# A change to a kernel

A Trainium2 kernel in raw Bass. Each change is traced through the code before it is run; then its result is given, and at the end why.

## The inputs

From the reference program:

~~~python
kernel_name = 'mk_conv_attn_hybrid_d2_conv_nchw128_r2_bd0cf8'
~~~

The reference program's inputs, by name, type and shape:

~~~text
x: float32 [16, 64, 56, 56]
L0_conv_w2: float32 [64, 64, 1, 3]
L0_conv_p6w: float32 [1, 64, 7, 1]
L0_conv_w7: float32 [64, 1, 1, 5]
L0_conv_w8: float32 [64, 1, 5, 5]
L0_conv_p9w: float32 [1, 1, 7, 64]
L1_attn_mask: bool [4, 2048]
L1_attn_wq_w: float32 [1024, 64]
L1_attn_wq_b: float32 [1024]
L1_attn_wk_w: float32 [1024, 64]
L1_attn_wk_b: float32 [1024]
L1_attn_wv_w: float32 [1024, 64]
L1_attn_wv_b: float32 [1024]
L1_attn_dense_w: float32 [64, 1024]
L1_attn_dense_b: float32 [64]
L1_ffn_gate_w: float32 [32, 64]
L1_ffn_gate_b: float32 [32]
L1_ffn_weight1: float32 [32, 65, 256]
L1_ffn_weight2: float32 [32, 257, 64]
~~~

## The kernel

This version passes the check below. Parts that the changes do not touch are left out, as marked.

~~~python
import math
import concourse.bass as bass
from concourse import mybir
from contextlib import ExitStack
F32, F16, BF16 = mybir.dt.float32, mybir.dt.float16, mybir.dt.bfloat16
ALU = mybir.AluOpType
ACT = mybir.ActivationFunctionType
AX = mybir.AxisListType
P = 128
IMAGES, C, H, W = 16, 64, 56, 56
S = H * W
PAIRS = IMAGES // 2
HEADS = 16
FEAT = HEADS * C
# ... lines 15 to 21 left out
GROUPS = [(g, min(GROUP, TILES - g)) for g in range(0, TILES, GROUP)]
NG = len(GROUPS)
SUB = PIX // 2
COLGROUP = 8
# ... lines 26 to 31 left out
COLS = SPLIT + 6
HALFP = 2 * H
COLGROUPS = [(g, min(COLGROUP, COLS - g)) for g in range(0, COLS, COLGROUP)]
# ... lines 35 to 38 left out
TAPS = [(8, k) for k in range(25)] + [(7, k) for k in (0, 1, 3, 4)]
POOL_UNITS = 2
POOL_PIECES = 25 * POOL_UNITS
DVE_PIECES = 25 * (NG - POOL_UNITS)
PIECES = DVE_PIECES + (len(TAPS) - 25) * NG
YT_TILES = [None, None, 0, 1]
SUM_TILES = [None, None, 0, 4]
STD_TILE = 8
SCALE_TILES = [None, None, 9, 10]
SPLIT_TILES = [None, None, 11, 12]
UTS_TILES = [None, 2, 13, 15]
DIAGONALS = 8
HALVES = (slice(0, C), slice(C, P))
# ... lines 52 to 58 stand in the diff
DEN_LAG, SUM_LAG, RECIP_LAG, RB_LAG, OUT_LAG, PARTS_LAG, FOLD_LAG = 4, 5, 6, 8, 9, 13, 18
FOLD_SLOTS = {8 * n + FOLD_LAG: n for n in range(NPIX)}
FRONT_SLOTS = {SLOTS + 1 + n: n for n in range(NPIX)}
LN2_SLOTS = {27: 0, 43: 1, 59: 2, 67: 3}
ALL_SLOTS = 68
BACK = 4
LN_EPS, GN_EPS, DEN_EPS = 1e-5, 1e-5, 1e-5
CONV_PARTS = [((2 * g * ROWS, (2 * g + 1) * ROWS), ROWS) for g in range(NG - 1)]
CONV_PARTS += [((H - ROWS, H - ROWS // 2), ROWS // 2)]
def slot_of_step(j, lag):
# ... lines 69 to 76 left out
    def at(self, pair, n):
        return self.sem, pair * (self.per * self.unit) + (self.setup + n) * self.unit
    def after(self, n):
        return self.sem, (self.setup + PAIRS * self.per + n) * self.unit
def program(nc, x, w2, p6w, w7, w8, p9w, wq_w, wq_b, wk_w, wk_b, wv_w, wv_b, dense_w, dense_b,
# ... lines 82 to 84 left out
    with ctx:
# ... lines 86 to 97 left out
        QSIZE = NCHUNK * PIX
# ... lines 99 to 102 left out
        E = region[:, QSIZE:QSIZE + 2 * FEAT].rearrange("p (b f) -> p b f", b=2)
# ... lines 104 to 154 left out
        BS = sb("BS", [P, NPIX, 6])
        MV = sb("MV", [P, 8])
        ST = sb("ST", [P, 2, 4, 2 * GROUP])
        MX = sb("MX", [C, 12])
        ps = {a: ctx.enter_context(nc.psum_tensor(f"ps_{a}", [P, 512 * (2 if a in "ABC" else 1)], F32))
              for a in "ABCDE"}
        turn = [0]
        def misc():
            turn[0] += 1
# ... lines 164 to 179 stand in the diff
                uses += [(("kp", k), "AB"[k % 2])]
                uses += [(("yt", YT_TILES.index(k)), "C")] if k in YT_TILES else []
# ... lines 182 to 189 stand in the diff
                uses += [(("qp", *divmod(j, 4)), "AB"[j % 2])] if j < SLOTS else []
                uses += [(("fold", FOLD_SLOTS[j]), "E")] if j in FOLD_SLOTS else []
                uses += [(("yt2", LN2_SLOTS[j]), "A")] if j in LN2_SLOTS else []
                uses += [(("rb", *divmod(j - RB_LAG, 4)), "C")] if 0 <= j - RB_LAG < SLOTS else []
                uses += [(("dsum", (j - SUM_LAG) // 4), "E")] if slot_of_step(j, SUM_LAG) else []
# ... lines 195 to 200 stand in the diff
                           else back_uses(True))
        final_uses = [("hid", "A")] + [(("eo", g), "BC"[g % 2]) for g in range(2)]
# ... lines 203 to 209 stand in the diff
        for span, uses in spans.items():
            base[span] = dict(count)
            for key, a in uses:
                count[a] += 1
                order[span, key] = (a, count[a] - base[span][a])
            if span == "loop":
                per_pair = {a: count[a] - base[span][a] for a in "ABCDE"}
                count = {a: base[span][a] + (PAIRS - 1) * per_pair[a] for a in "ABCDE"}
        filled_s = {a: signal(f"ps_{a}_filled") for a in "ABCDE"}
        emptied_s = {a: signal(f"ps_{a}_emptied") for a in "ABCDE"}
        spare = {a: int(a in "DE") for a in "ABCDE"}
        class Here:
            def __init__(self, span, pair=0):
                self.span, self.pair = span, pair
            def value(self, a, n):
                if self.span == "loop":
                    return self.pair * per_pair[a] + (base["loop"][a] + n)
                return base[self.span][a] + n
            def area(self, key):
                return ps[order[self.span, key][0]]
            def room(self, key):
                a, n = order[self.span, key]
                return emptied_s[a].sem, self.value(a, n - 1 + spare[a])
            def filled(self, key):
                a, n = order[self.span, key]
                return filled_s[a].sem, self.value(a, n)
            def emptied(self, key):
                a, n = order[self.span, key]
                return emptied_s[a].sem, self.value(a, n + spare[a])
            def all_emptied(self, keys):
                return list({order[self.span, k][0]: self.emptied(k) for k in keys}.values())
            def all_before(self, which="ABC"):
                return [(emptied_s[a].sem, self.value(a, spare[a])) for a in which]
            def fill(self, key):
                return filled_s[order[self.span, key][0]].sem, 1
            def empty(self, key):
                return emptied_s[order[self.span, key][0]].sem, 1
# ... lines 247 to 250 left out
        def passed(eng):
            eng.sem_inc(waits_passed.sem, 1)
# ... lines 253 to 262 left out
        taps_done = signal("taps_done", PIECES, setup=FIRST_PIECES - PIECES)
        ln1_sums = signal("ln1_sums", NG)
        ln1_std = signal("ln1_std", NG)
        ln2_sums = signal("ln2_sums", NG)
        ln2_std = signal("ln2_std", NG)
        un1_ready = signal("un1_ready", NG)
        un2_ready = signal("un2_ready", NG)
        u_high = signal("u_high", NG)
        u_split = signal("u_split", NG)
# ... lines 272 to 279 left out
        t_stored = signal("t_stored", 1, unit=16)
# ... lines 281 to 327 left out
        def _(sp):
# ... lines 329 to 351 left out
            def pair_of_images(here):
                pair = here.pair
                for w in here.all_before():
                    sp.wait_ge(*w)
                    passed(sp)
                if here.span == "loop":
# ... lines 358 to 360 left out
                sp.wait_ge(*here.emptied(("fold", NPIX - 1)))
                passed(sp)
                if here.span == "loop":
                    sp.dma_start(t_keep[bass.ds(pair * P, P), :], Y[:, :]).then_inc(t_stored.sem, 16)
                    sp.wait_ge(*w_ready.at(pair, 1))
                    sp.dma_start(w_keep[bass.ds(pair * C, C), :], EW).then_inc(w_stored.sem, 16)
            with sp.Fori(0, PAIRS - 1) as pair:
                pair_of_images(Here("loop", pair))
            pair_of_images(Here("last", PAIRS - 1))
            end = Here("final")
            def last_load(k):
# ... lines 372 to 374 left out
                if k == BACK:
                    sp.wait_ge(*end.emptied("hid"))
                sp.dma_start(LW[b], w_keep[q * C:(q + 1) * C, :]).then_inc(last_w[b - 1].sem, 16)
            sp.wait_ge(*t_stored.at(PAIRS - 1, 0))
            sp.wait_ge(*w_stored.at(PAIRS - 1, 0))
            last_load(1)
            for w in Here("last").all_emptied([("lg", n) for n in range(NPIX)]):
# ... lines 382 to 385 left out
            sp.wait_ge(*Here("last").emptied("pool"))
# ... lines 387 to 392 left out
            for w in end.all_emptied([("eo", 0), ("eo", 1)]):
# ... lines 394 to 403 left out
            for k in range(PAIRS):
                b, n = last_buffer(k)
                q = LAST_ORDER[k]
                for w in end.all_emptied([("add", k, n) for n in range(NPIX)]):
                    sp.wait_ge(*w)
                sp.dma_start(out_v[q * P:(q + 1) * P, :], LT[b]).then_inc(last_out[b].sem, 16)
                if 2 <= k < PAIRS - BACK + 1:
                    last, turns = last_buffer(k - 1)
                    sp.wait_ge(*last_out[last].after(turns))
# ... lines 413 to 416 left out
        def _(pool):
# ... lines 418 to 430 left out
            def pair_of_images(here):
# ... lines 432 to 444 left out
                def tap_sum(m):
                    cut = slice(m % POOL_UNITS * 2 * PIX, (m % POOL_UNITS + 1) * 2 * PIX)
                    if m >= POOL_UNITS:
                        pool.wait_ge(*pool_taps.at(pair + 1, m - POOL_UNITS + 1))
                        passed(pool)
# ... lines 450 to 452 left out
                def split(s):
# ... lines 454 to 456 left out
                    passed(pool)
# ... lines 458 to 463 left out
                    passed(pool)
# ... lines 465 to 470 left out
                    passed(pool)
                for j in range(SLOTS + POOL_LAG):
                    if slot_of_step(j, RECIP_LAG + 1):
                        split((j - RECIP_LAG - 1) // 4)
                    if here.span == "loop" and POOL_LAG <= j < POOL_LAG + POOL_PIECES:
                        tap_sum(j - POOL_LAG)
            with pool.Fori(0, PAIRS - 1) as pair:
                pair_of_images(Here("loop", pair))
            pair_of_images(Here("last", PAIRS - 1))
            pool.wait_ge(*Here("last").emptied("pool"))
            pool.memset(OD, 0.0).then_inc(od_zeroed.sem, 1)
        @block.scalar
        def _(act):
            act.wait_ge(*zeroed.first(1))
            act.wait_ge(*loaded.first(1))
            def group_norm(here):
                act.wait_ge(*here.filled("gvar"))
                act.activation(MV[:, 6:7], here.area("gvar")[:, 0:1], ACT.Sqrt, bias=EPS[:, 0:1])\
                    .then_inc(*here.empty("gvar"))
# ... lines 490 to 496 left out
            def tokens(here, which, g):
                key, (t, m) = ({1: "yt", 2: "yt2"}[which], g), GROUPS[g]
                act.wait_ge(*here.filled(key))
                src = here.area(key)[:, 0:m * P].rearrange("p (t c) -> p t c", c=P)
                full = m if g < NG - 1 else m - 1
                ins = act.activation(UT[which][:, t:t + full, :], src[:, 0:full], ACT.Copy)
                if full < m:
                    ins = act.activation(UT[which][0:LAST, t + full, :], src[0:LAST, full], ACT.Copy)
                ins.then_inc(*here.empty(key))
# ... lines 506 to 515 left out
            def split_tokens(here, g):
                for i in range(2):
                    key, (t, m) = ("uts", i, g), GROUPS[g]
                    n = min(S - t * P, m * P)
                    act.wait_ge(*here.filled(key))
                    act.activation(UTS[i][:, t * P:t * P + n], here.area(key)[:, 0:512].bitcast(F16)[:, 0:n],
                                   ACT.Copy).then_inc(*here.empty(key))
            def routing_weights(here):
                for g in range(2):
                    key, m = ("wt", g), (16 if g == 0 else TILES - 16)
                    act.wait_ge(*here.filled(key))
                    src = here.area(key)[:, 0:m * C].rearrange("p (t e) -> p t e", e=C)
                    full = m if g == 0 else m - 1
                    ins = act.activation(WT[:, 16 * g:16 * g + full, :], src[:, 0:full], ACT.Copy)
# ... lines 530 to 551 stand in the diff
                    .then_inc(exp_ready.sem, 1)
                act.wait_ge(*l2_ready.at(here.pair, 1))
                act.activation(L2, L2, ACT.Exp, bias=MX[:, 8:9]).then_inc(exp_ready.sem, 1)
            def tap_product(here, pair, m):
                g, k = m % POOL_UNITS, m // POOL_UNITS
                if m == 0:
                    act.wait_ge(*g_ready.at(pair, 1))
                if m >= 3:
                    act.wait_ge(*pool_taps.at(pair, m - 2))
                act.activation(PRODUCT[m % 3].rearrange("p (h w) -> p h w", w=W),
# ... lines 562 to 570 left out
            def pair_of_images(here):
                pair = here.pair
                for k in range(KTILES):
                    r = tile_rows(k % TILES)
                    act.wait_ge(*here.filled(("kp", k)))
                    act.activation(E[0:r, k % 2], here.area(("kp", k))[0:r, :], ACT.Exp,
                                   bias=NEG1[0:r, 0:1]).then_inc(e_ready.sem, 1)
                    if k in YT_TILES:
                        tokens(here, 1, YT_TILES.index(k))
                    if k == STD_TILE:
                        for g in (2, 3):
                            deviations(ln1_sums, ln1_std, pair, g)
                    if k in SPLIT_TILES:
                        high_part(pair, SPLIT_TILES.index(k))
                    if k in UTS_TILES:
                        split_tokens(here, UTS_TILES.index(k))
                    if k == VAR_TILE and here.span == "loop":
# ... lines 588 to 591 left out
                for j in range(ALL_SLOTS):
                    if j < SLOTS:
                        key = ("qp", *divmod(j, 4))
                        act.wait_ge(*here.filled(key))
                        act.activation(EQ[:, j % 2], here.area(key)[:, :]
                                       .rearrange("p (c n) -> p c n", c=2)[:, :, 0:PIX],
                                       ACT.Exp, bias=NEG1[:, 0:1]).then_inc(eq_ready.sem, 1)
                    if here.span == "loop" and PRODUCT_SLOT <= j < PRODUCT_SLOT + POOL_PIECES:
                        tap_product(here, pair + 1, j - PRODUCT_SLOT)
                    if j in LN2_SLOTS:
                        tokens(here, 2, LN2_SLOTS[j])
                    if j - 5 in LN2_SLOTS:
# ... lines 604 to 609 stand in the diff
                    act.wait_ge(*here.filled(key))
                    act.activation(U2[:, t * P:t * P + n], here.area(key)[:, 0:n], ACT.Copy)\
                        .then_inc(*here.empty(key))
                for n in range(NPIX):
                    key = ("lg", n)
                    act.wait_ge(*here.filled(key))
                    act.activation(LG[:, n * PIX:(n + 1) * PIX], here.area(key)[0:C, 0:PIX], ACT.Identity,
                                   bias=GBC[:, 0:1]).then_inc(*here.empty(key))
                if here.span == "loop":
                    back(here, pair + 1, True)
                else:
                    shares(here)
                    routing_weights(here)
            start = Here("setup")
# ... lines 624 to 629 stand in the diff
            pair_of_images(Here("last", PAIRS - 1))
            end = Here("final")
            act.wait_ge(*end.filled("hid"))
            act.activation(HID, end.area("hid")[:, :].rearrange("p (a e b) -> p a e b", a=2, b=IMAGES),
                           ACT.Gelu).then_inc(*end.empty("hid"))
        @block.vector
        def _(dve):
            links = [0]
            now = [vstep.first]
            def link(ins):
# ... lines 640 to 703 left out
            def group_norm(pair, n):
# ... lines 705 to 707 left out
                if n == NPIX - 1:
                    dve.wait_ge(*stats.at(pair, NPIX))
                    passed(dve)
                    dve.bn_aggr(out=MV[:, 0:2], in_=BS[:, :, :]).then_inc(gn_mean.sem, 1)
            def group_norm_variance(here):
                dve.wait_ge(*here.filled("gmean"))
                link(dve.tensor_copy(MV[:, 2:3], here.area("gmean")[:, 0:1]))
                link(dve.tensor_tensor(out=MV[:, 3:4], in0=MV[:, 0:1], in1=MV[:, 2:3], op=ALU.subtract))
                link(dve.tensor_tensor(out=MV[:, 4:5], in0=MV[:, 3:4], in1=MV[:, 3:4], op=ALU.mult))
                dve.tensor_tensor(out=MV[:, 5:6], in0=MV[:, 4:5], in1=MV[:, 1:2], op=ALU.add)\
                    .then_inc(*here.empty("gmean"))
            def group_norm_apply(here):
                dve.wait_ge(*here.emptied("gvar"))
# ... lines 721 to 724 left out
            def depthwise(here, pair, count, limit=PIECES):
                first = here.span == "setup"
                end = min(piece[0] + count, FIRST_PIECES if first else limit)
                for m in range(piece[0], end):
                    if first:
                        (which, k), g = FIRST_TAPS[m // NG], m % NG
                        if m >= NG:
                            dve.wait_ge(*taps_done.first(m - NG + 1))
                    elif m < DVE_PIECES:
                        which, k, g = 8, m // (NG - POOL_UNITS), POOL_UNITS + m % (NG - POOL_UNITS)
                        if m >= NG - POOL_UNITS:
                            dve.wait_ge(*taps_done.at(pair, m - (NG - POOL_UNITS) + 1))
                    else:
                        (which, k), g = TAPS[25 + (m - DVE_PIECES) // NG], (m - DVE_PIECES) % NG
                        if m == DVE_PIECES:
                            dve.wait_ge(*pool_taps.at(pair, POOL_PIECES))
                        if m >= DVE_PIECES + NG or g >= POOL_UNITS:
                            dve.wait_ge(*taps_done.at(pair, m - NG + 1))
                    if m == 0:
                        dve.wait_ge(*g_ready.at(pair, 1))
                    row = 2 * g * ROWS
                    rows = min(2 * ROWS, H - row)
                    if which == 8:
                        window, w = g_window(row + 2 * (k // 5), 2 * (k % 5) - 4, rows), W8C
                    else:
                        window, w = T2[:, row + 3:row + rows + 3, k:k + W], W7C
                        if k == 0:
                            for at in here.all_emptied([("t2", n) for n in range(2 * g, min(2 * g + 2, NPIX))]):
                                dve.wait_ge(*at)
                    chunk = X[:, row * W:(row + rows) * W].rearrange("p (h w) -> p h w", w=W)
                    dve.scalar_tensor_tensor(out=chunk, in0=window, scalar=w[:, k:k + 1], in1=chunk,
                                             op0=ALU.mult, op1=ALU.add).then_inc(taps_done.sem, 1)
                piece[0] = end
            def taps(here):
                dve.wait_ge(*here.filled("t3"))
                t3 = here.area("t3")[:, 0:4 * C].rearrange("p (i c) -> p i c", i=4)
                link(dve.tensor_copy(OS[:, 0, 0:3 * C], here.area("t3")[:, C:4 * C]))
                for i in range(4):
                    k = 3 - i
                    ins = dve.scalar_tensor_tensor(out=L10[:, k, :], in0=t3[:, i, :], scalar=P6[:, k:k + 1],
                                                   in1=P9T[:, k, :], op0=ALU.mult, op1=ALU.mult)
                link(ins)
                dve.tensor_tensor(out=L10[:, 3, :], in0=L10[:, 3, :], in1=D7[:, :], op=ALU.add)\
                    .then_inc(*here.empty("t3"))
                dve.wait_ge(*here.filled("t3t"))
                for i in range(1, 4):
                    k = 3 + i
                    ins = dve.scalar_tensor_tensor(
                        out=L10[:, k, :], in0=here.area("t3t")[:, (i - 1) * C:i * C], scalar=P6[:, k:k + 1],
                        in1=P9T[:, k, :], op0=ALU.mult, op1=ALU.mult)
                ins.then_inc(*here.empty("t3t"))
            def conv_residual(here, pair, g):
                key, (parts, rows) = ("conv", g), CONV_PARTS[g]
                dve.wait_ge(*here.filled(key))
                if g == 0:
                    dve.wait_ge(*(taps_done.first(FIRST_PIECES) if here.span == "setup"
                                  else taps_done.at(pair, PIECES)))
                for b, row in enumerate(parts):
                    cut = slice(row * W, (row + rows) * W)
                    for i in range(2):
                        ins = dve.tensor_tensor(
                            out=Y[HALVES[i], cut], in0=here.area(key)[HALVES[i ^ b], i * 512:i * 512 + rows * W],
                            in1=X[HALVES[i], cut], op=ALU.add)
                ins.then_inc(*here.empty(key))
            def norm_part(here, which, sums, g, part):
# ... lines 790 to 792 left out
                if part == 0:
                    dve.wait_ge(*here.emptied(({1: "yt", 2: "yt2"}[which], g)))
# ... lines 795 to 804 left out
            def norm_sums(here, which, sums, g):
                for part in range(4):
                    norm_part(here, which, sums, g, part)
# ... lines 808 to 815 left out
            def norm1_scale(pair, g):
                t, m = GROUPS[g]
                link(norm_scale(1, ln1_std, pair, g))
                dve.memset(UN[1][:, 2 * t:2 * t + 2 * m, C - 1:C], 1.0).then_inc(un1_ready.sem, 1)
            def low_part(pair, g):
                t, m = GROUPS[g]
                dve.wait_ge(*u_high.at(pair, g + 1))
                dve.tensor_tensor(out=UHL[:, 2 * t:2 * t + 2 * m, 1, :], op=ALU.subtract,
                                  in0=UN[1][:, 2 * t:2 * t + 2 * m, :],
                                  in1=UHL[:, 2 * t:2 * t + 2 * m, 0, :]).then_inc(u_split.sem, 1)
            def routing(here):
                for w in here.all_emptied([("lg", n) for n in range(NPIX)]):
                    dve.wait_ge(*w)
                passed(dve)
                if here.span == "loop":
                    dve.wait_ge(*pool_taps.at(here.pair + 1, POOL_PIECES))
                    passed(dve)
                link(dve.max(out=MX[:, 0:8], in_=LG))
                dve.tensor_scalar(MX[:, 8:9], MX[:, 0:1], -1.0, None, ALU.mult).then_inc(lmax_ready.sem, 1)
                dve.match_replace(out=L2, in_to_replace=MX[:, 0:8], in_values=LG, imm_value=LOW)\
                    .then_inc(l2_ready.sem, 1)
            def shares(here):
                dve.wait_ge(*exp_ready.at(here.pair, 2))
                link(dve.tensor_tensor(out=EW, in0=EW, in1=L2, op=ALU.subtract))
                link(dve.reciprocal(MX[:, 10:11], MX[:, 9:10]))
                dve.tensor_scalar(EW, EW, MX[:, 10:11], None, ALU.mult).then_inc(w_ready.sem, 1)
            def pooled(here):
                dve.wait_ge(*here.filled("pool"))
                for i in range(2):
                    ins = dve.tensor_copy(
                        PT[0:C, :, bass.ds(2 * here.pair + i, 1)].rearrange("p e a -> p (e a)"),
# ... lines 847 to 872 stand in the diff
                if k == 0:
                    dve.wait_ge(*w_stored.at(here.pair, 0))
                if k >= 3:
                    dve.wait_ge(*products_done(k - 3, here))
                dve.scalar_tensor_tensor(out=KT[0:r, k % 3], in0=E[0:r, k % 2], scalar=1.0,
                                         in1=here.area(key)[0:r, :], op0=ALU.min, op1=ALU.max)\
                    .then_inc(*here.empty(key))
            def head_matrices(here, i):
                for g in range(2):
# ... lines 882 to 918 left out
            def den_reciprocal(here, s):
                dve.wait_ge(*here.emptied(("dsum", s)))
# ... lines 921 to 935 left out
            def pair_of_images(here):
                pair = here.pair
                conv = here.span == "loop"
                for k in range(KTILES):
                    k_features(here, k)
                    for g in (2, 3):
                        if 0 <= k - SUM_TILES[g] < 4:
                            norm_part(here, 1, ln1_sums, g, k - SUM_TILES[g])
                    if k in SCALE_TILES:
                        norm1_scale(pair, SCALE_TILES.index(k))
                    if k in SPLIT_TILES:
                        low_part(pair, SPLIT_TILES.index(k))
                    if conv and STATS_TILE <= k < STATS_TILE + NPIX:
                        group_norm(pair + 1, k - STATS_TILE)
                    if conv and k == CENTRE_TILE:
                        group_norm_variance(here)
                    if conv and k == NORM_TILE:
                        group_norm_apply(here)
                    if conv and k > NORM_TILE:
                        depthwise(here, pair + 1, K_PIECES)
                for i in range(2):
                    head_matrices(here, i)
                for j in range(ALL_SLOTS):
# ... lines 959 to 977 left out
                    if conv:
                        depthwise(here, pair + 1, Q_PIECES[j % 4], DVE_PIECES) if j < SLOTS + POOL_LAG else \
                            depthwise(here, pair + 1, DRAIN_PIECES)
                norm_sums(here, 2, ln2_sums, NG - 1)
                norm_scale(2, ln2_std, pair, NG - 1).then_inc(un2_ready.sem, 1)
                if conv:
                    depthwise(here, pair + 1, FRONT_PIECES)
                if here.span == "loop":
                    back(here, pair + 1, pair)
                else:
                    routing(here)
                    shares(here)
                    pooled(here)
# ... lines 991 to 994 left out
            back(start, 0, None)
            assert links[0] == VSETUP, links[0]
            with dve.Fori(0, PAIRS - 1) as pair:
                links[0] = piece[0] = 0
                now[0] = lambda n: vstep.at(pair, n)
                pair_of_images(Here("loop", pair))
# ... lines 1001 to 1003 left out
            pair_of_images(Here("last", PAIRS - 1))
# ... lines 1005 to 1021 left out
        def _(pe):
# ... lines 1023 to 1035 left out
            pe.wait_ge(*start.emptied("wd"))
# ... lines 1037 to 1051 left out
            pe.wait_ge(*start.emptied("gw"))
            def group_norm(here, pair, key):
                pe.wait_ge(*(gn_mean.at(pair, 1) if key == "gmean" else here.emptied("gmean")))
                pe.wait_ge(*here.room(key))
                column = MV[:, 0:1] if key == "gmean" else MV[:, 5:6]
# ... lines 1057 to 1068 left out
            def correlations(here):
                for g, (j, m) in enumerate(COLGROUPS):
                    key = ("ucol", g)
                    pe.wait_ge(*here.room(key))
                    for a in range(m):
                        at = 4 + 4 * PITCH + j + a
                        ins = pe.transpose(here.area(key)[0:HALFP, a * P:(a + 1) * P],
                                           G[:, at:at + (HALFP - 1) * SPLIT + 1:SPLIT], IDN[:, :])
                    ins.then_inc(*here.fill(key))
                for w in here.all_emptied([("ucol", g) for g in range(len(COLGROUPS))]):
                    pe.wait_ge(*w)
                pe.wait_ge(*here.room("t3"))
                for j in range(SPLIT):
                    for half in HALVES:
                        ins = pe.matmul(here.area("t3")[half, 0:4 * C], UCOL[0:HALFP, j, half],
                                        UCOL[0:HALFP, j:j + 7:2, half], start=j == 0, stop=j == SPLIT - 1)
                ins.then_inc(*here.fill("t3"))
            def turned_correlations(here):
                pe.wait_ge(*here.emptied("t3"))
                pe.wait_ge(*here.room("t3t"))
                passed(pe)
                for i in range(3):
                    for half in HALVES:
                        ins = pe.matmul(here.area("t3t")[half, i * C:(i + 1) * C], OS[half, 0, i * C:(i + 1) * C],
                                        IDN[half, half], start=True, stop=True)
                ins.then_inc(*here.fill("t3t"))
            def conv(here, g):
                key, (parts, rows) = ("conv", g), CONV_PARTS[g]
                pe.wait_ge(*here.room(key))
                passed(pe)
                first = here.span == "setup"
                def quarters(weights, window, start, stop):
                    for b, row in enumerate(parts):
                        for i in range(2):
                            ins = pe.matmul(here.area(key)[HALVES[i ^ b], i * 512:i * 512 + rows * W],
                                            weights[HALVES[i]], window(row)[HALVES[i]], start=start, stop=stop)
                    return ins
                for j in range(DIAGONALS if first else 0):
                    k = 25 - DIAGONALS + j
                    quarters(DIAG[:, j, :], lambda row: g_window(row + 2 * (k // 5), 2 * (k % 5) - 4, rows),
                             j == 0, False)
                if g == 0:
                    pe.wait_ge(*here.emptied("t3t"))
                    passed(pe)
                    for w in here.all_emptied([("t2", m) for m in range(NPIX)]):
                        pe.wait_ge(*w)
                    passed(pe)
                for k in range(7):
                    ins = quarters(L10[:, k, :], lambda row: T2[:, row + k:row + k + rows, 2:2 + W],
                                   k == 0 and not first, k == 6)
                ins.then_inc(*here.fill(key))
            def to_tokens(here, which, g):
                key, (t, m) = ({1: "yt", 2: "yt2"}[which], g), GROUPS[g]
                pe.wait_ge(*here.room(key))
                passed(pe)
                for a in range(m):
                    r, at = tile_rows(t + a), (t + a) * P
                    ins = pe.transpose(here.area(key)[0:r, a * P:(a + 1) * P], Y[:, at:at + r], IDN[:, :])
                ins.then_inc(*here.fill(key))
            def split_tokens(here, pair, g):
                pe.wait_ge(*u_split.at(pair, g + 1))
                for i in range(2):
                    key, (t, m) = ("uts", i, g), GROUPS[g]
                    pe.wait_ge(*here.room(key))
                    passed(pe)
                    half = here.area(key)[:, 0:512].bitcast(F16)
                    for a in range(m):
                        r = tile_rows(t + a)
                        ins = pe.transpose(half[:, a * P:a * P + r],
                                           UHL[0:r, 2 * (t + a) + i].rearrange("p s c -> p (s c)"), IDH[0:r, 0:r])
                    ins.then_inc(*here.fill(key))
            def routing_weights(here):
                pe.wait_ge(*w_ready.at(here.pair, 1))
                for g in range(2):
                    key = ("wt", g)
                    pe.wait_ge(*here.room(key))
                    passed(pe)
                    for t in range(16 * g, min(16 * g + 16, TILES)):
                        r = tile_rows(t)
                        ins = pe.transpose(here.area(key)[0:r, t % 16 * C:(t % 16 + 1) * C],
                                           EW[:, t * P:t * P + r], IDN[0:C, 0:C])
                    ins.then_inc(*here.fill(key))
            def pool_tokens(here):
                for w in here.all_emptied([("wt", 0), ("wt", 1)]):
                    pe.wait_ge(*w)
                pe.wait_ge(*here.room("pool"))
                for t in range(TILES):
                    r = tile_rows(t)
                    ins = pe.matmul(here.area("pool")[:, 0:C], UT[2][0:r, t, :], WT[0:r, t, :],
# ... lines 1158 to 1178 stand in the diff
                if i == 0 and t in [g for g, _ in GROUPS[1:]]:
                    for w in here.all_emptied([("uts", j, t // GROUP) for j in range(2)]):
                        pe.wait_ge(*w)
                pe.wait_ge(*here.room(key))
                for n in range(2):
                    cut = slice(n * 512, (n + 1) * 512)
                    for m, w in enumerate((WKH, WKL)):
                        ins = pe.matmul(here.area(key)[0:r, cut], UTS[i][:, t * P:t * P + r], w[:, cut],
                                        start=m == 0, stop=m == 1)
                ins.then_inc(*here.fill(key))
            def k_products(here, k):
# ... lines 1190 to 1194 left out
                pe.wait_ge(*here.emptied(("kp", k)))
# ... lines 1196 to 1206 left out
            def head_matrices(here, i):
                for b in range(1 + i):
                    pe.wait_ge(*here.emptied(("kv", i, b)))
# ... lines 1210 to 1228 left out
            def q_denominators(here, s, g):
                key, i = ("den", s), s % 2
                if g == 0:
                    pe.wait_ge(*here.room(key))
                    if s < 2:
                        for w in here.all_emptied([("m", i, 0), ("m", i, 1)]):
                            pe.wait_ge(*w)
                        passed(pe)
                for w in here.all_emptied([("qp", s, 2 * g), ("qp", s, 2 * g + 1)]):
# ... lines 1238 to 1244 left out
            def q_sums(here, s):
                key = ("dsum", s)
                pe.wait_ge(*here.emptied(("den", s)))
# ... lines 1248 to 1265 left out
            def q_output(here, s, cc):
# ... lines 1267 to 1269 left out
                pe.wait_ge(*here.emptied(("rb", s, cc)))
# ... lines 1271 to 1277 left out
            def q_fold(here, n):
                key = ("fold", n)
                pe.wait_ge(*here.emptied(("out", 2 * n + 1)))
# ... lines 1281 to 1285 left out
            def pair_of_images(here):
# ... lines 1287 to 1289 left out
                for k in range(KTILES + 2):
                    if k < KTILES:
                        k_project(here, k)
                    if k in YT_TILES:
                        to_tokens(here, 1, YT_TILES.index(k))
                    if k >= 2:
                        k_products(here, k - 2)
                    if k in UTS_TILES:
                        split_tokens(here, pair, UTS_TILES.index(k))
                    if here.span == "loop" and k == MEAN_TILE:
                        group_norm(here, pair + 1, "gmean")
                    if here.span == "loop" and k == VAR_TILE:
                        group_norm(here, pair + 1, "gvar")
                for i in range(2):
                    head_matrices(here, i)
                for j in range(ALL_SLOTS):
# ... lines 1306 to 1311 left out
                    if j in LN2_SLOTS:
                        pe.wait_ge(*here.emptied(("fold", min(2 * LN2_SLOTS[j] + 1, NPIX - 1))))
                        to_tokens(here, 2, LN2_SLOTS[j])
                    if slot_of_step(j, SUM_LAG):
                        q_sums(here, (j - SUM_LAG) // 4)
                    if slot_of_step(j, DEN_LAG):
                        q_denominators(here, (j - DEN_LAG) // 4, 1)
                    if here.span == "loop" and j in FRONT_SLOTS:
                        front(here, pair + 1, [FRONT_SLOTS[j]])
                    if 0 <= j - OUT_LAG < SLOTS:
# ... lines 1322 to 1327 stand in the diff
                    pe.wait_ge(*here.room(key))
                    passed(pe)
                    for a in range(m):
                        r = tile_rows(t + a)
                        ins = pe.transpose(here.area(key)[:, a * P:a * P + r], UT[2][0:r, t + a, :],
                                           IDN[0:r, 0:r])
                    ins.then_inc(*here.fill(key))
                for w in here.all_emptied([("u2", g) for g in range(NG)]):
                    pe.wait_ge(*w)
                for n in range(NPIX):
                    key = ("lg", n)
                    pe.wait_ge(*here.room(key))
                    pe.matmul(here.area(key)[0:C, 0:PIX], GWT[:, :], U2[:, n * PIX:(n + 1) * PIX],
                              start=True, stop=True).then_inc(*here.fill(key))
                if here.span == "loop":
                    back(here, pair + 1, True)
                else:
                    routing_weights(here)
                    pool_tokens(here)
# ... lines 1347 to 1352 stand in the diff
            pair_of_images(Here("last", PAIRS - 1))
            end = Here("final")
            pe.wait_ge(*w1_loaded.after(1))
            pe.wait_ge(*end.room("hid"))
            pe.wait_ge(*Here("last").emptied("pool"))
            for e in range(EXPERTS):
                for a in range(2):
                    col = (a * EXPERTS + e) * IMAGES
                    ins = pe.matmul(end.area("hid")[:, col:col + IMAGES], W1S[:, e, a * P:(a + 1) * P],
                                    PT[:, e, :], start=True, stop=True)
            ins.then_inc(*end.fill("hid"))
            pe.wait_ge(*end.emptied("hid"))
# ... lines 1365 to 1425 left out
~~~

## The check

Each version is built for the chip and then run in the instruction-level simulator with its race detector on. The run must end, and the outputs must be finite and agree with the reference within bounds. A version can fail by a data race, a semaphore race, a deadlock, NaN or inf, wrong values, a read of memory that it has not written, or a refusal by the build. The simulator fills memory that was never written with NaN and refuses most reads of bytes that still belong to an earlier tile.

## Change 1, to the kernel above

~~~diff
--- before.py
+++ after.py
@@ -52,7 +52,7 @@
 CORR_SCALE = -1.0 / math.sqrt(S * 7 * C)
 FIRST_TAPS = TAPS[:25 - DIAGONALS] + TAPS[25:]
 FIRST_PIECES = len(FIRST_TAPS) * NG
-STATS_TILE, MEAN_TILE, CENTRE_TILE, VAR_TILE, NORM_TILE = 3, 12, 13, 15, 16
+STATS_TILE, MEAN_TILE, CENTRE_TILE, VAR_TILE, NORM_TILE = 3, 12, 12, 14, 15
 K_PIECES, FRONT_PIECES, Q_PIECES, DRAIN_PIECES = 1, PIECES, (1, 0, 0, 1), 1
 PRODUCT_SLOT, POOL_LAG = 3, 4
 SLOTS = 4 * STEPS
@@ -164,16 +164,13 @@
             return "ABC"[turn[0] % 3]
         def front_uses(first=0):
             return [(("t2", n), misc()) for n in range(first, NPIX)]
+        def correlation_uses():
+            return [(("ucol", g), misc()) for g in range(len(COLGROUPS))] + [("t3", "D")]
         def back_uses(routing):
-            uses = [(("ucol", g), misc()) for g in range(len(COLGROUPS))]
-            uses += [("t3", "D")]
-            uses += [(("wt", g), misc()) for g in range(2)] if routing else []
-            uses += [("t3t", misc())] + ([("pool", "E")] if routing else [])
-            for g in range(NG):
-                uses += [(("conv", g), misc())]
-                uses += [(("yt", g - 1), misc())] if g in (1, 2) else []
-                uses += [(("uts", i, 0), misc()) for i in range(2)] if g == 2 else []
-            return uses
+            uses = [("t3t", "C"), (("conv", 0), "A"), (("conv", 1), "B"), (("yt", 0), "C"), (("conv", 2), "A"),
+                    (("yt", 1), "B")]
+            uses += [(("wt", 0), "A"), (("wt", 1), "B"), ("pool", "E")] if routing else []
+            return uses + [(("uts", 0, 0), "D"), (("uts", 1, 0), "E"), (("conv", 3), "C")]
         def pair_uses(last):
             uses = []
             for k in range(KTILES):
@@ -182,8 +179,8 @@
                 uses += [(("kv", 0, 0), "C")] if k == 2 else []
                 if k in UTS_TILES:
                     uses += [(("uts", i, UTS_TILES.index(k)), "DE"[i]) for i in range(2)]
-                uses += [("gmean", "D")] if k == MEAN_TILE and not last else []
-                uses += [("gvar", "E")] if k == VAR_TILE and not last else []
+                uses += [("gmean", "E")] if k == MEAN_TILE and not last else []
+                uses += [("gvar", "D")] if k == VAR_TILE and not last else []
                 uses += [(("kv", 1, 0), "D"), (("kv", 1, 1), "E")] if k == TILES else []
             uses += [(("m", i, g), misc()) for i in range(2) for g in range(2)]
             for j in range(ALL_SLOTS):
@@ -195,6 +192,7 @@
                 uses += [(("den", (j - 2) // 4), "E")] if slot_of_step(j, 2) else []
                 uses += [(("t2", FRONT_SLOTS[j]), "AB"[j % 2])] if j in FRONT_SLOTS and not last else []
                 uses += [(("out", (j - OUT_LAG) // 4), "D")] if slot_of_step(j, OUT_LAG) else []
+            uses += [] if last else correlation_uses()
             uses += [(("u2", g), misc()) for g in range(NG)]
             uses += [(("lg", n), misc()) for n in range(NPIX)]
             return uses + ([(("wt", g), misc()) for g in range(2)] + [("pool", "D")] if last
@@ -203,7 +201,7 @@
         final_uses += [(("add", q, n), "ABC"[(q * NPIX + n) % 3]) for q in range(PAIRS) for n in range(NPIX)]
         spans = {
             "setup": [(k, misc()) for k in ("wk", "wq", "wd", "vd", "w2", "gw")]
-            + [("gmean", misc()), ("gvar", misc())] + front_uses() + back_uses(False),
+            + [("gmean", misc()), ("gvar", misc())] + front_uses() + correlation_uses() + back_uses(False),
             "loop": pair_uses(False), "last": pair_uses(True), "final": final_uses}
         order, base = {}, {}
         count = dict.fromkeys("ABCDE", 0)
@@ -530,22 +528,25 @@
                     if full < m:
                         ins = act.activation(WT[0:LAST, 16 * g + full, :], src[0:LAST, full], ACT.Copy)
                     ins.then_inc(*here.empty(key))
-            def back(here, pair, routing):
+            def columns(here):
                 for g, (j, m) in enumerate(COLGROUPS):
                     key = ("ucol", g)
                     act.wait_ge(*here.filled(key))
                     act.activation(UCOL[0:HALFP, j:j + m, :],
                                    here.area(key)[0:HALFP, 0:m * P].rearrange("p (j c) -> p j c", c=P),
                                    ACT.Copy).then_inc(*here.empty(key))
+            def back(here, pair, routing):
                 if routing:
                     shares(here)
+                for g in range(2):
+                    tokens(here, 1, g)
+                if routing:
                     routing_weights(here)
                 for g in range(2):
-                    tokens(here, 1, g)
-                    if g == 1:
-                        split_tokens(here, 0)
                     deviations(ln1_sums, ln1_std, pair, g)
                     high_part(pair, g)
+                    if g == 0:
+                        split_tokens(here, 0)
             def shares(here):
                 act.wait_ge(*lmax_ready.at(here.pair, 1))
                 act.activation(EW, LG, ACT.Exp, bias=MX[:, 8:9], accum_out=MX[:, 9:10])\
@@ -604,6 +605,8 @@
                         deviations(ln2_sums, ln2_std, pair, LN2_SLOTS[j - 5])
                     if here.span == "loop" and j in FRONT_SLOTS:
                         front(here, [FRONT_SLOTS[j]])
+                if here.span == "loop":
+                    columns(here)
                 deviations(ln2_sums, ln2_std, pair, NG - 1)
                 for g, (t, m) in enumerate(GROUPS):
                     key, n = ("u2", g), min(S - t * P, m * P)
@@ -624,6 +627,7 @@
             act.wait_ge(*zeroed.first(2))
             group_norm(start)
             front(start, range(NPIX))
+            columns(start)
             back(start, 0, False)
             with act.Fori(0, PAIRS - 1) as pair:
                 pair_of_images(Here("loop", pair))
@@ -847,26 +851,26 @@
                         here.area("pool")[i * C:(i + 1) * C, i * EXPERTS:(i + 1) * EXPERTS])
                 ins.then_inc(*here.empty("pool"))
             def back(here, pair, before):
+                if before is None:
+                    depthwise(here, pair, 51)
+                    taps(here)
+                    depthwise(here, pair, FIRST_PIECES)
+                else:
+                    depthwise(here, pair, PIECES)
+                    taps(here)
+                    dve.wait_ge(*t_stored.at(before, 1))
+                    routing(here)
+                conv_residual(here, pair, 0)
                 if before is not None:
-                    routing(here)
-                    depthwise(here, pair, 7)
                     shares(here)
+                for g in (1, 2):
+                    conv_residual(here, pair, g)
+                    norm_sums(here, 1, ln1_sums, g - 1)
+                    norm1_scale(pair, g - 1)
+                    low_part(pair, g - 1)
+                conv_residual(here, pair, 3)
                 if before is not None:
-                    depthwise(here, pair, PIECES)
-                else:
-                    depthwise(here, pair, 51)
-                taps(here)
-                if before is None:
-                    depthwise(here, pair, PIECES)
-                if before is not None:
-                    dve.wait_ge(*t_stored.at(before, 1))
                     pooled(here)
-                for g in range(NG):
-                    conv_residual(here, pair, g)
-                    if g in (1, 2):
-                        norm_sums(here, 1, ln1_sums, g - 1)
-                        norm1_scale(pair, g - 1)
-                        low_part(pair, g - 1)
             def k_features(here, k):
                 r, key = tile_rows(k % TILES), ("kp", k)
                 dve.wait_ge(*e_ready.at(here.pair, k + 1))
@@ -1158,21 +1162,20 @@
                                     start=t == 0, stop=t == TILES - 1)
                 ins.then_inc(*here.fill("pool"))
             def back(here, pair, routing):
-                correlations(here)
+                turned_correlations(here)
+                conv(here, 0)
+                conv(here, 1)
+                for g in (0, 1):
+                    pe.wait_ge(*here.emptied(("conv", g)))
+                    passed(pe)
+                    to_tokens(here, 1, g)
+                    if g == 0:
+                        conv(here, 2)
                 if routing:
                     routing_weights(here)
-                turned_correlations(here)
-                if routing:
                     pool_tokens(here)
-                for g in range(NG):
-                    conv(here, g)
-                    if g in (1, 2):
-                        for w in here.all_emptied([("conv", m) for m in range(g)]):
-                            pe.wait_ge(*w)
-                        passed(pe)
-                        to_tokens(here, 1, g - 1)
-                    if g == 2:
-                        split_tokens(here, pair, 0)
+                split_tokens(here, pair, 0)
+                conv(here, 3)
             def k_project(here, k):
                 key, (i, t) = ("kp", k), divmod(k, TILES)
                 r = tile_rows(t)
@@ -1322,6 +1325,8 @@
                         q_output(here, *divmod(j - OUT_LAG, 4))
                     if slot_of_step(j, 2):
                         q_denominators(here, (j - 2) // 4, 0)
+                if here.span == "loop":
+                    correlations(here)
                 for g, (t, m) in enumerate(GROUPS):
                     key = ("u2", g)
                     pe.wait_ge(*un2_ready.at(pair, g + 1))
@@ -1347,6 +1352,7 @@
             group_norm(start, 0, "gmean")
             group_norm(start, 0, "gvar")
             front(start, 0, range(NPIX))
+            correlations(start)
             back(start, 0, False)
             with pe.Fori(0, PAIRS - 1) as pair:
                 pair_of_images(Here("loop", pair))
~~~

### Trace

1. Hunks in order.
- Tile constants: CENTRE_TILE 13→12, VAR_TILE 15→14, NORM_TILE 16→15.
- Use lists: `back_uses` gets fixed areas. The `ucol` and `t3` uses split off into `correlation_uses`.
- `gmean` moves to E and `gvar` to D.
- `correlation_uses()` is placed before `u2` in the loop, and after `front_uses()` in setup.
- ACT: `columns` is split out of `back`. `back` is now shares, tokens 0 and 1, routing weights, then deviation and high part per g, with `split_tokens` after g=0. Two calls of `columns` are added.
- DVE `back`: taps, routing, residual 0, shares, residuals 1 and 2 with the norms, residual 3, `pooled`.
- PE `back`: turned correlations, conv 0, conv 1, yt 0, conv 2, yt 1, wt, pool, uts, conv 3. Two calls of `correlations` are added.

2. Tile constants. Can `gmean` and `gvar` be served one tile sooner? Statistics start at k=3, one pixel block per tile. PE issues `gmean` at the end of k=12, after `k_products(here, 10)`. DVE at k=12 does `k_features`, then waits `here.filled("gmean")`. From DVE, PE needs only earlier products plus `gn_mean`, so there is no loop between the two. ACT serves `gvar` at k=14 and DVE waits `emptied("gvar")` at k=15.

3. Do D and E keep their order around those tiles? At k=13 the list has uts 0 on D and uts 1 on E; `gmean` (E) precedes them at k=12. `gvar` (D) follows at k=14, then the uts pair at k=15. PE issues in that order: `split_tokens` stands before `group_norm` inside one k. Room for uts 1 at k=13 needs `gmean` emptied, which DVE does at k=12. Room for `gvar` at k=14 needs uts 0 emptied, which ACT does at k=13. These waits resolve.

4. `depthwise` starts at k=16, since `k > NORM_TILE`, one tile earlier. Its first piece waits `g_ready.at(pair, 1)`. `end` is capped by `limit`, and before `back` the loop tops up with `depthwise(here, pair + 1, FRONT_PIECES)`. The total stays 25·2 + 4·4 = 66, assuming NG = 4 as `YT_TILES` has four entries. The count closes.

5. Correlations in the loop. PE transposes G into `ucol`, waits for all to be emptied, waits room for `t3` on D, and fills it. ACT's `columns` stands after its slot loop and before the last deviations and `u2`. The list has ucol, t3, u2, lg in the same order. Nothing in `columns` waits on DVE's last norm. `t3` stays in D until DVE's `taps` in `back`, and no `u2` or `lg` use takes D, because `misc()` yields only A, B and C. The group closes with `stop=j == SPLIT - 1` before any later use of D.

6. Setup `back`. PE waits `emptied("t3")`, served by DVE `taps` after 51 pieces. The t3t transpose on C is emptied by `taps`. DVE then completes FIRST_PIECES and waits `filled(("conv", 0))`. In the setup span `conv(here, 0)` runs 8 diagonals with start at j=0, then seven taps, without needing DVE beyond `t3t`. Uts 0 on D follows `t3`, already emptied. Uts 1 on E has no pool before it, since routing is False. ACT empties both after `high_part(pair, 0)`; PE's wait on `u_split` is met by DVE's `low_part(pair, 0)`, which comes after residual 1. Conv 3 takes C after yt 0, emptied by ACT. Setup gets through.

7. Loop `back`, first half, pair 0. DVE: depthwise, `taps`, `t_stored` wait, `routing`, then residual 0. `routing` waits for the `lg` areas emptied by ACT, and these precede `back` there. PE: t3t (C), conv 0 (A), conv 1 (B). DVE adds residual 0 and empties A. PE turns yt 0 into C and runs conv 2 into A. Meanwhile DVE `shares` waits `exp_ready.at(here.pair, 2)`; ACT gave both increments in its own `shares` from `lmax_ready` and `l2_ready`. DVE then does `w_ready`, residual 1 and the norm of group 0. The `norm_sums` wait on yt 0 is met by ACT tokens 0.

8. PE next: yt 1 into B after conv 1 is emptied, then `routing_weights`. Room for wt 0 on A needs conv 2 emptied. Does DVE reach residual 2 without wt? Residual 2 comes after `norm_sums(.., 0)`, `norm1_scale(pair, 0)` and `low_part(pair, 0)`. These need ACT's `deviations` and `high_part` for g=0, but ACT's `back` puts `routing_weights(here)` before both. ACT there waits `here.filled(("wt", 0))`. PE fills wt 0 only once A is emptied of conv 2, by DVE's residual 2.

9. Is the norm of group 0 really dependent on ACT's deviation? DVE's `norm1_scale` calls `norm_scale(1, ln1_std, pair, g)`, whose body is left out but which takes `ln1_std`. In addition `low_part` prints `dve.wait_ge(*u_high.at(pair, g + 1))`, and ACT's `high_part(pair, g)` is the only producer shown by name, its body also unprinted. In the printed order `low_part(pair, 0)` comes after `conv_residual(here, pair, 1)` and before `conv_residual(here, pair, 2)`. So DVE waits on ACT, ACT on PE, PE on DVE: a cycle by the named signals.

10. Is there a second cycle wholly on printed lines? The E uses of `back_uses` in the loop are `("pool", "E")` and then `(("uts", 1, 0), "E")`. `room` is `self.value(a, n - 1 + spare[a])` and `emptied` is `self.value(a, n + spare[a])`. Room for uts 1 therefore equals `emptied("pool")`; the spare of 1 is in both. With pool at n, uts 1 at n+1 waits for n+1, reached only by the pool's release.

11. Who releases the pool area? DVE's `pooled`: `ins.then_inc(*here.empty("pool"))`. In DVE's `back` it stands after `conv_residual(here, pair, 3)`, which waits `here.filled(("conv", 3))`. PE runs `split_tokens(here, pair, 0)` before `conv(here, 3)`, and its i=1 trip waits `here.room(key)`. PE waits for `pooled`, `pooled` stands behind residual 3, and residual 3 waits for PE's conv 3. No other engine empties `pool`, and D for uts 0 cannot help. The old DVE code ran `pooled` before the residuals.

12. Remaining places. The `last` span does not call `back`. `t_stored.at(before, 1)` still precedes the first write to Y. `routing`, `shares` and `taps` keep their number of links, so the `vstep` totals do not shift. No operand is new in kind.

13. Forecast: building and setup get through. In the first loop trip PE, ACT and DVE should stop in `back` on every schedule. The first block is the wt 0 cycle of step 8; the pool cycle of step 11 would stop PE and DVE even without it. No race or wrong value found comes before the stop.

Verdict before the run: it deadlocks (chance of passing: 3 in 100).

### Result

The version deadlocked.

~~~text
DeadlockException: Deadlock detected!
simulate(): machine quiescent with 10 timeline(s) still parked — deadlock:
  Core 0: ACT waits for PE, PE waits for ACT.
  The program has branches, so an instruction said to be still to come may never run.
  Core 0: ACT is stuck at I-2266 (Activation, kernel.py:527): ps_A_filled (Sem100) is 77 and must be >= 78. PE I-6157 (Matmult, kernel.py:1189) adds 1 on each pass of its loop, and PE is stuck in that loop at I-8823; 152 more instructions would add to it.
  Core 0: PE is stuck at I-8823 (EventSemaphore, just before kernel.py:1152): ps_A_emptied (Sem105) is 76 and must be >= 77. ACT I-1921 (Activation, kernel.py:500) adds 1 on each pass of its loop, and ACT is stuck in that loop at I-2266; 152 more instructions would add to it.
  Core 0: SP is stuck at I-91 (EventSemaphore): ps_A_emptied (Sem105) is 76 and must be >= 78. ACT I-1921 (Activation, kernel.py:500) adds 1 on each pass of its loop, and ACT is stuck in that loop at I-2266; 152 more instructions would add to it.
  Core 0: DVE is stuck at I-4742 (Reciprocal, kernel.py:817): ln1_std (Sem122) is 4 and must be >= 5. A
~~~

## Trying a fix

Step 8 found it: ACT's I-2266 awaits `ps_A_filled` 78 (wt 0), while PE's I-8823 awaits `ps_A_emptied` 77, which residual 2 supplies. DVE's `ln1_std` wait (4, needs 5) holds that back; its text is cut. Residual 2 and step 11's `pooled` must precede the norms.

~~~diff
--- before.py
+++ after.py
@@ -866,10 +866,11 @@
                 for g in (1, 2):
                     conv_residual(here, pair, g)
+                if before is not None:
+                    pooled(here)
+                for g in (1, 2):
                     norm_sums(here, 1, ln1_sums, g - 1)
                     norm1_scale(pair, g - 1)
                     low_part(pair, g - 1)
                 conv_residual(here, pair, 3)
-                if before is not None:
-                    pooled(here)
             def k_features(here, k):
                 r, key = tile_rows(k % TILES), ("kp", k)
~~~

Residual 2 now needs only PE's conv 2, so wt 0 gets its room, ACT's `routing_weights` ends and the pool fills. `pooled` then frees E for uts 1 before conv 3. Area order, link order and counts stay. The risk is what the deadlock hid: uts 0 moved to D and E, while `all_before` defaults to A, B and C; residual 3 still follows `split_tokens` through `u_high`, which likely covers it. Left-out buffer overlaps are the other risk. Chance of passing: 77 in 100.

The patched version passed the check.

The run confirms that both area cycles are gone; the patched version was not run on a chip. The patch cures the fault with a stricter order than it needs: group 0's norm now stands behind residual 2 and, in the loop, `pooled`. "Must precede the norms" is too strong: ACT could instead run `deviations` and `high_part` for g = 0 before `routing_weights`. That would break only the wt 0 cycle; `pooled` would still have to precede `norm1_scale(pair, 1)` and residual 3. The cover that the try claims for uts 0 rests on left-out lines, since the increment of `u_high` is not printed, and no run tested the move of residual 2 or that of `pooled` alone.

## Why change 1 failed

The rule comes from the code: `room` demands the previous use's release, and each engine's stream runs in order. So the release that a fill waits for may not stand behind work which that fill must feed. Before the change PE ran `routing_weights` ahead of every conv, which kept wt 0 clear of conv 2. A chip would hang too: the Trainium skill's hang page lists unsatisfiable semaphore waits as a cause.

The trace in hindsight. The forecast was right. Steps 8 and 11 decided it, and both hold. Recounted: 25·2 + 4·4 = 66 pieces, and pool at n with uts 1 at n+1 share one threshold, n+1 with the spare. Step 9 rested on the left-out bodies of `norm_scale` and `high_part`; the message settles the first, since DVE is stuck at a Reciprocal on `ln1_std`. Step 12's claim about link totals can be read from the diff: it neither adds nor removes a call of `link`, and `routing`, `shares` and `taps` keep their 1, 2 and 2. The failing run did not reach the pool cycle. The patched version does not have it, because `pooled` precedes residual 3. It also precedes `norm1_scale(pair, 1)`, which matters because ACT's `split_tokens` stands before its deviations for g = 1.

To carry over. When a change reassigns PSUM areas or reorders their fills or releases, find for each use the engine that empties the previous use of that area, and check that this release does not stand behind something the new use must feed, through every engine's program order.
